# A change to a kernel

A Trainium2 kernel in Tile for eight cores. Each change is traced through the code before it is run; then its result is given, and at the end why.

## The inputs

From the reference program:

~~~python
kernel_name = 'mk_conv_preact_d1_conv_nchw256_e681e6'
_drawn_inputs = setup_float32
def setup_float32(seed: int = 0):
    np.random.seed(seed)
    _w = jnp.asarray
    def _rec_inputs():
        import jax
        import jax.numpy as jnp
        _gk = jax.random.key(0)
        x = 1.508e-05 + 1 * jax.random.normal(jax.random.fold_in(_gk, 1), (4, 256, 256, 256), jnp.float32)
        return x
    x = _rec_inputs()
    def _L0_conv_setup():
        import jax, jax.numpy as jnp
        import numpy as np
        N = 4
        C = 256
        H = 256
        W = 256
        P = 32
        W_GRAD = 0.5
        W_ACT = 0.5
        PROP = 0.5
        def _grad_mag(x):
            n, c, h, w = x.shape
            xf = x.reshape(n * c, 1, h, w)
            gx = jnp.array([[[[-1.0, 0.0, 1.0]]]], dtype=x.dtype)
            gy = jnp.array([[[[-1.0], [0.0], [1.0]]]], dtype=x.dtype)
            dn = ('NCHW', 'OIHW', 'NCHW')
            ex = jax.lax.conv_general_dilated(xf, gx, (1, 1), ((0, 0), (1, 1)), dimension_numbers=dn)
            ey = jax.lax.conv_general_dilated(xf, gy, (1, 1), ((1, 1), (0, 0)), dimension_numbers=dn)
            return (jnp.abs(ex) + jnp.abs(ey)).reshape(n, c, h, w)
        key = jax.random.key(0)
        x = jax.random.normal(key, (N, C, H, W), dtype=jnp.float32)
        return {'x': x}
    _L0_conv_all = _L0_conv_setup()
    _L0_conv_in = {k: v for k, v in _L0_conv_all.items() if k in ()}
    del _L0_conv_all
    return {
        "x": x,
    }
def setup_float32(seed=0):
    import zlib
    import numpy as np
    out = dict(_drawn_inputs(seed))
    spreads = {}
    factors = {}
    for name, (base, spread) in spreads.items():
        noise = np.random.default_rng([zlib.crc32(name.encode()), seed]).standard_normal(out[name].shape)
        drawn = base * np.exp(spread * noise) if base else spread * noise
        out[name] = jnp.asarray(drawn.astype(out[name].dtype))
    for name, factor in factors.items():
        out[name] = (out[name] * factor).astype(out[name].dtype)
    return out
def setup_inputs():
    return {k: jnp.asarray(v).astype(jnp.bfloat16) for k, v in setup_float32(0).items()}
~~~

## The kernel

This version passes the check below.

~~~python
from contextlib import ExitStack
import numpy as np
from concourse import mybir, bass
from concourse.libnrt import get_dma_mask_from_physical, PhysicalAddress, logical_to_physical_core_id
BF = mybir.dt.bfloat16
F32 = mybir.dt.float32
OP = mybir.AluOpType
AF = mybir.ActivationFunctionType
AX = mybir.AxisListType
ET = mybir.EngineType
N, C, H, W = 4, 256, 256, 256
NCORE = 8
SLOTS = 4
NEL = 8 * H * W
TINY = -1e-37
def input_shard_spec():
    return {}
def _consts():
    p = np.arange(128)
    c, hs = p // 16, p % 16
    h2, c2, pr2 = p // 64, (p // 8) % 8, p % 8
    cols = {}
    m64 = np.arange(64)
    pair = ((c[:, None] == m64 // 8) & ((hs // 2)[:, None] == m64 % 8)).astype(np.float32)
    cols["pair"] = pair
    cols["pos"] = 0.5 * pair
    cols["neg"] = -0.5 * pair
    cols["sht"] = ((p[:, None] == p[None, :] - 1) & (hs[None, :] != 0)).astype(np.float32)
    cols["shb"] = ((p[:, None] == p[None, :] + 1) & (hs[None, :] != 15)).astype(np.float32)
    for h in range(2):
        cols[f"exp{h}"] = (
            (h2[:, None] == h) & (c2[:, None] == c[None, :]) & (pr2[:, None] == (hs // 2)[None, :])
        ).astype(np.float32)
    nb = sum(v.shape[1] for v in cols.values())
    cols["edge"] = np.stack([hs == 0, hs == 15], 1).astype(np.float32)
    cols["dsel"] = ((h2 * 8 + c2)[:, None] == np.arange(16)[None, :]).astype(np.float32)
    cols["prsel"] = (pr2[:, None] == np.arange(8)[None, :]).astype(np.float32)
    cols["rep8"] = ((p[:, None] < 8) & (p[:, None] == pr2[None, :])).astype(np.float32)
    cols["idx"] = np.broadcast_to(np.arange(256, dtype=np.float32), (128, 256)).copy()
    off, o = {}, 0
    for k, v in cols.items():
        off[k] = (o, o + v.shape[1])
        o += v.shape[1]
    arr = np.concatenate(list(cols.values()), 1).astype(np.float32)
    cab = np.zeros((8, 128, 2), np.float32)
    for r in range(8):
        for q in range(2):
            cab[r, :, q] = 32 * r + 16 * q + 8 * h2 + c2
    return arr, off, nb, cab
def kernel(tc, ins, outs):
    nc = tc.nc
    x, out = ins["x"], outs[0]
    groups = [list(range(8))]
    arr, off, nb, cab = _consts()
    ctab = nc.inline_tensor(arr, name="ctab")
    cabt = nc.inline_tensor(cab, name="cabt")
    pid = nc.sync.partition_id()
    with ExitStack() as es:
        P = lambda name, bufs: es.enter_context(tc.sbuf_pool(name=name, bufs=bufs))
        PS = lambda name, bufs: es.enter_context(tc.psum_pool(name=name, bufs=bufs))
        cp = P("cp", 1)
        xp = P("xp", 8)
        mp = P("mp", 1)
        rp = P("rp", 2)
        sp = P("sp", 4)
        kp = P("kp", 2)
        psA, psX, psM, psR = PS("psA", 2), PS("psX", 2), PS("psM", 2), PS("psR", 2)
        es.enter_context(tc.manual_schedule())
        cf = cp.tile([128, arr.shape[1]], F32, name="cf")
        nc.sync.dma_start(out=cf[:], in_=ctab[:, :])
        cabs = cp.tile([128, 2], F32, name="cabs")
        nc.sync.dma_start(out=cabs[:], in_=cabt[bass.ds(pid, 1), :, :].rearrange("a p q -> (a p) q"))
        def load(n):
            tiles = []
            for s in range(SLOTS):
                xt = xp.tile([128, 16, W], BF, name="xt")
                nc.sync.dma_start(
                    out=xt[:].rearrange("p r w -> p (r w)"),
                    in_=x[n, bass.ds(pid * 32 + 8 * s, 8)].rearrange("c (hs r) w -> (c hs) (r w)", r=16),
                )
                tiles.append(xt)
            return tiles
        xts = {0: load(0)}
        cb = cp.tile([128, nb], BF, name="cb")
        nc.vector.tensor_copy(cb[:], cf[:, 0:nb])
        B = lambda k: cb[:, off[k][0]:off[k][1]]
        Fc = lambda k: cf[:, off[k][0]:off[k][1]]
        ones = cp.tile([128, 128], F32, name="ones")
        nc.gpsimd.memset(ones[:], 1.0)
        epsb = cp.tile([128, 1], F32, name="epsb")
        nc.gpsimd.memset(epsb[:], 1e-5)
        tie = cp.tile([128, 2, 256], F32, name="tie")
        for q in range(2):
            nc.vector.tensor_scalar(tie[:, q, :], Fc("idx"), cabs[:, q:q + 1], TINY, OP.is_lt, OP.mult)
        junk = cp.tile([128, 16 * W], BF, name="junk")
        def scores(n):
            st = {"rstd": [], "nmr": []}
            mine = kp.tile([8, 2, 128], F32, name="mine")
            for q in range(2):
                acc = psA.tile([128, 2, W], F32, name="acc")
                xs = psX.tile([128, 2, W], F32, name="xs")
                xsb = kp.tile([128, 2, W], F32, name="xsb")
                r2 = sp.tile([128, 8], F32, name="r2")
                mP = sp.tile([128, 2], F32, name="mP")
                for h in range(2):
                    s = 2 * q + h
                    xt = xts[n][s]
                    lo, hi = 64 * h, 64 * h + 64
                    ssq = sp.tile([128, 1], F32, name="ssq")
                    nc.scalar.activation(junk[:], xt[:].rearrange("p r w -> p (r w)"), AF.Square, accum_out=ssq[:])
                    for j in range(8):
                        nc.tensor.matmul(xs[lo:hi], B("pair"), xt[:, 2 * j:2 * j + 2, :], start=(j == 0), stop=(j == 7))
                    nc.scalar.copy(xsb[lo:hi], xs[lo:hi])
                    mx = mp.tile([128, 16, W], BF, name="mx")
                    my = mp.tile([128, 16, W], BF, name="my")
                    mm = mp.tile([128, 16, W], BF, name="mm")
                    nc.vector.tensor_reduce(r2[lo:hi], xsb[lo:hi].rearrange("p a (k w) -> p k a w", k=8), AX.XY, OP.add)
                    r2t = sp.tile([128, 1], F32, name="r2t")
                    nc.vector.tensor_reduce(r2t[lo:hi], r2[lo:hi], AX.X, OP.add)
                    stp = psM.tile([128, 512], F32, name="psm")
                    nc.tensor.matmul(stp[:, 0:1], ones[lo:hi, :], r2t[lo:hi], start=True, stop=True)
                    nc.tensor.matmul(stp[:, 1:2], ones[:], ssq[:], start=True, stop=True)
                    mv = sp.tile([128, 2], F32, name="mv")
                    nc.vector.tensor_scalar(mv[:], stp[:, 0:2], 1.0 / NEL, None, OP.mult)
                    nv = sp.tile([128, 1], F32, name="nv")
                    nc.vector.scalar_tensor_tensor(nv[:], mv[:, 0:1], mv[:, 0:1], mv[:, 1:2], OP.mult, OP.subtract)
                    nc.vector.tensor_scalar(nv[:], nv[:], 0.0, None, OP.min)
                    sd = sp.tile([128, 1], F32, name="sd")
                    nc.scalar.activation(sd[:], nv[:], AF.Sqrt, bias=epsb[:], scale=-1.0)
                    m16 = sp.tile([128, 1], BF, name="m16")
                    nc.vector.tensor_copy(m16[:], mv[:, 0:1])
                    m16f = sp.tile([128, 1], F32, name="m16f")
                    nc.vector.tensor_copy(m16f[:], m16[:])
                    em = sp.tile([128, 2], F32, name="em")
                    nc.vector.tensor_scalar(em[:], Fc("edge"), m16f[:], None, OP.mult)
                    rstd = kp.tile([128, 1], F32, name=f"rstd{s}")
                    nc.vector.reciprocal(rstd[:], sd[:])
                    nmr = kp.tile([128, 1], F32, name=f"nmr{s}")
                    nc.vector.tensor_scalar(nmr[:], mv[:, 0:1], rstd[:], -1.0, OP.mult, OP.mult)
                    st["rstd"].append(rstd)
                    st["nmr"].append(nmr)
                    nc.gpsimd.tensor_copy(mP[lo:hi, 0:1], m16f[lo:hi])
                    nc.gpsimd.tensor_copy(mP[lo:hi, 1:2], rstd[lo:hi])
                    shp = psM.tile([128, 512], F32, name="psm")
                    nc.tensor.matmul(shp[:, 0:256], B("sht"), xt[:, 15, :], start=True, stop=True)
                    nc.tensor.matmul(shp[:, 256:512], B("shb"), xt[:, 0, :], start=True, stop=True)
                    hal = kp.tile([128, 2, W], BF, name="hal")
                    for e in range(2):
                        nc.scalar.activation(hal[:, e, :], shp[:, 256 * e:256 * e + 256], AF.Identity, bias=em[:, e:e + 1])
                    nc.vector.tensor_tensor(mx[:, :, 0:254], xt[:, :, 0:254], xt[:, :, 2:256], OP.max)
                    nc.vector.tensor_tensor(my[:, 1:15, :], xt[:, 0:14, :], xt[:, 2:16, :], OP.max)
                    nc.vector.tensor_tensor(my[:, 0, :], hal[:, 0, :], xt[:, 1, :], OP.max)
                    nc.vector.tensor_tensor(my[:, 15, :], xt[:, 14, :], hal[:, 1, :], OP.max)
                    nc.vector.tensor_scalar(mm[:], xt[:], m16f[:], None, OP.max)
                    A = acc[lo:hi]
                    mms = []
                    for j in range(1, 7):
                        mms.append((A, "pair", my[:, 2 * j:2 * j + 2, :]))
                    for j in range(8):
                        mms.append((A[:, :, 1:255], "pair", mx[:, 2 * j:2 * j + 2, 0:254]))
                    mms.append((A, "pos", xt[:, 0:16:15, :]))
                    for j in (0, 7):
                        mms.append((A, "pair", my[:, 2 * j:2 * j + 2, :]))
                    mms.append((A, "neg", hal[:]))
                    for j in range(8):
                        mms.append((A, "pair", mm[:, 2 * j:2 * j + 2, :]))
                    for j in range(8):
                        mms.append((A[:, :, 0:256:255], "pair", mm[:, 2 * j:2 * j + 2, 1:255:253]))
                    for i, (o, wk, r) in enumerate(mms):
                        nc.tensor.matmul(o, B(wk), r, start=(i == 0), stop=(i == len(mms) - 1), skip_group_check=True)
                r1 = sp.tile([128, 8], F32, name="r1")
                nc.vector.tensor_reduce(r1[:], acc[:].rearrange("p a (k w) -> p k a w", k=8), AX.XY, OP.add)
                f = sp.tile([128, 2, 9], F32, name="f")
                m16x = sp.tile([128, 2], F32, name="m16x")
                nc.vector.tensor_scalar(m16x[:, 0:1], mP[:, 0:1], 16.0, None, OP.mult)
                nc.vector.tensor_scalar(m16x[:, 1:2], mP[:, 0:1], 1024.0, None, OP.mult)
                nc.vector.tensor_tensor(f[:, :, 1:8], xsb[:, :, 31:224:32], xsb[:, :, 32:225:32], OP.subtract)
                nc.vector.tensor_scalar(f[:, :, 0:1], xsb[:, :, 0:1], -1.0, m16x[:, 0:1], OP.mult, OP.add)
                nc.vector.tensor_scalar(f[:, :, 8:9], xsb[:, :, 255:256], m16x[:, 0:1], None, OP.subtract)
                d = sp.tile([128, 9], F32, name="d")
                nc.vector.tensor_tensor(d[:], f[:, 0, :], f[:, 1, :], OP.add)
                hb = sp.tile([128, 8], F32, name="hb")
                nc.vector.tensor_tensor(hb[:], d[:, 0:8], d[:, 1:9], OP.subtract)
                t1 = sp.tile([128, 8], F32, name="t1")
                nc.vector.scalar_tensor_tensor(t1[:], r2[:], -5.0, hb[:], OP.mult, OP.subtract)
                nc.vector.scalar_tensor_tensor(t1[:], r1[:], 2.0, t1[:], OP.mult, OP.add)
                S = kp.tile([128, 8], F32, name=f"S{q}")
                nc.vector.tensor_scalar(S[:], t1[:], m16x[:, 1:2], mP[:, 1:2], OP.subtract, OP.mult)
                st[f"S{q}"] = S
                rd = sp.tile([128, 16, 8], F32, name="rd")
                nc.vector.tensor_tensor(
                    rd[:], S[:].unsqueeze(1).broadcast_to([128, 16, 8]),
                    Fc("dsel").unsqueeze(2).broadcast_to([128, 16, 8]), OP.mult)
                gp = psM.tile([128, 512], F32, name="psm")
                nc.tensor.matmul(gp[0:8, 0:128], Fc("prsel"), rd[:].rearrange("p a b -> p (a b)"), start=True, stop=True)
                nc.scalar.copy(mine[:, q, :], gp[0:8, 0:128])
            st["mine"] = mine
            return st
        def exchange(st):
            every = kp.tile([8, NCORE, 256], F32, name="every")
            with tc.collective(replica_groups=groups, shared_outs=[every[:]], sems=1) as cc:
                (rs,) = cc.sems
                inc = cc.remote_dma_broadcast_einops(
                    every[:], st["mine"][:].rearrange("p a b -> p (a b)"), remote_sem=rs, repeat="R p f -> S p R f")
                cc.wait_inc(rs, inc, acquire=[every[:]])
            st["every"] = every
        def apply(n, st):
            ev = st["every"][:].rearrange("p r (c k) -> p k (r c)", k=8)
            cnt = kp.tile([128, 2, 8], F32, name="cnt")
            jr = sp.tile([128, 256], BF, name="jr")
            for k2 in range(4):
                R = psR.tile([128, 2, 256], F32, name="R")
                nc.tensor.matmul(R[:], Fc("rep8")[0:8, :], ev[:, 2 * k2:2 * k2 + 2, :], start=True, stop=True)
                for kk in range(2):
                    k = 2 * k2 + kk
                    for q in range(2):
                        nc.vector.scalar_tensor_tensor(
                            jr[:], R[:, kk, :], st[f"S{q}"][:, k:k + 1], tie[:, q, :],
                            OP.subtract, OP.is_gt, accum_out=cnt[:, q, k:k + 1])
            mk = kp.tile([128, 2, 8], BF, name="mk")
            nc.vector.tensor_scalar(mk[:], cnt[:], 127.5, None, OP.is_lt)
            for s in range(SLOTS):
                q, h = s // 2, s % 2
                ep = psM.tile([128, 512], F32, name="psm")
                nc.tensor.matmul(ep[:, 0:8], B(f"exp{h}"), mk[:, q, :], start=True, stop=True)
                ab = sp.tile([128, 2, 8], F32, name="ab")
                nc.vector.tensor_scalar(ab[:, 0, :], ep[:, 0:8], st["rstd"][s][:], 1.0, OP.mult, OP.add)
                nc.vector.tensor_scalar(ab[:, 1, :], ep[:, 0:8], st["nmr"][s][:], None, OP.mult)
                xt = xts[n][s]
                for k in range(8):
                    v = xt[:, :, 32 * k:32 * k + 32]
                    nc.vector.tensor_scalar(v, v, ab[:, 0, k:k + 1], ab[:, 1, k:k + 1], OP.mult, OP.add)
        def own_store(n):
            for s in range(SLOTS):
                nc.sync.dma_start(
                    out=out[n, 8 * s:8 * s + 8].rearrange("c (hs r) w -> (c hs) (r w)", r=16),
                    in_=xts[n][s][:].rearrange("p r w -> p (r w)"), cond=(pid == 0))
        def rounds(n, lst):
            for j in lst:
                s, hf = j // 2, j % 2
                recv = rp.tile([128, 7, 8 * W], BF, name="recv")
                src = xts[n][s]
                with tc.collective(replica_groups=groups, shared_outs=[recv[:]], sems=1,
                                   alternate_barrier_sems=True) as cc:
                    (rs,) = cc.sems
                    for arm in tc.SwitchCoreId([ET.Pool], n=128):
                        r = arm.logical % 8
                        base = arm.logical - r
                        if r == 0:
                            cc.wait_entry_barrier(synchronizes=[])
                            tot = sum(
                                bin(get_dma_mask_from_physical(logical_to_physical_core_id(base + t), int(arm))).count("1")
                                for t in range(1, 8))
                            cc.wait_inc(rs, tot, acquire=[recv[:]])
                        else:
                            tp = logical_to_physical_core_id(base)
                            pa = PhysicalAddress.from_phys(tp)
                            cc.remote_dma(
                                recv[:, r - 1, :], src[:, 8 * hf:8 * hf + 8, :].rearrange("p r w -> p (r w)"),
                                remote_sem=rs, pid=pa.pnc, routing_id=pa.rid,
                                dma_engine_mask=get_dma_mask_from_physical(int(arm), tp))
                ov = out[n].rearrange("(r s c) (hs f rr) w -> r s f (c hs) (rr w)", r=8, s=4, hs=16, f=2)
                nc.sync.dma_start(
                    out=ov[1:8, s, hf].rearrange("r p e -> p r e"), in_=recv[:], cond=(pid == 0))
        sts = {}
        sts[0] = scores(0)
        exchange(sts[0])
        xts[1] = load(1)
        apply(0, sts[0])
        for n in range(N):
            own_store(n)
            if n + 1 < N:
                sts[n + 1] = scores(n + 1)
            rounds(n, range(0, 4))
            if n + 1 < N:
                exchange(sts[n + 1])
                apply(n + 1, sts[n + 1])
            rounds(n, range(4, 8))
            if n + 2 < N:
                xts[n + 2] = load(n + 2)
~~~

## The check

Each version is built for the chip and then run in the instruction-level simulator with its race detector on. The run must end, and the outputs must be finite and agree with the reference within bounds. A version can fail by a data race, a semaphore race, a deadlock, NaN or inf, wrong values, a read of memory that it has not written, or a refusal by the build. The simulator fills memory that was never written with NaN and refuses most reads of bytes that still belong to an earlier tile. Tile gives a tile its slot at its first write; tiles of one tag take their slots in the order in which the code first writes them, while other ready work may be reordered; a deadlock over slots is found when the kernel is built.

## Change 1, to the kernel above

~~~diff
--- before.py
+++ after.py
@@ -11,6 +11,7 @@
 N, C, H, W = 4, 256, 256, 256
 NCORE = 8
 SLOTS = 4
+NRING = 3
 NEL = 8 * H * W
 TINY = -1e-37
 def input_shard_spec():
@@ -31,12 +32,12 @@
         cols[f"exp{h}"] = (
             (h2[:, None] == h) & (c2[:, None] == c[None, :]) & (pr2[:, None] == (hs // 2)[None, :])
         ).astype(np.float32)
+    cols["idx"] = np.broadcast_to(np.arange(256, dtype=np.float32), (128, 256)).copy()
     nb = sum(v.shape[1] for v in cols.values())
     cols["edge"] = np.stack([hs == 0, hs == 15], 1).astype(np.float32)
     cols["dsel"] = ((h2 * 8 + c2)[:, None] == np.arange(16)[None, :]).astype(np.float32)
     cols["prsel"] = (pr2[:, None] == np.arange(8)[None, :]).astype(np.float32)
     cols["rep8"] = ((p[:, None] < 8) & (p[:, None] == pr2[None, :])).astype(np.float32)
-    cols["idx"] = np.broadcast_to(np.arange(256, dtype=np.float32), (128, 256)).copy()
     off, o = {}, 0
     for k, v in cols.items():
         off[k] = (o, o + v.shape[1])
@@ -52,7 +53,8 @@
     x, out = ins["x"], outs[0]
     groups = [list(range(8))]
     arr, off, nb, cab = _consts()
-    ctab = nc.inline_tensor(arr, name="ctab")
+    cbt = nc.inline_tensor(arr[:, :nb].astype(mybir.dt.np(BF)), name="cbt")
+    cft = nc.inline_tensor(np.ascontiguousarray(arr[:, nb:]), name="cft")
     cabt = nc.inline_tensor(cab, name="cabt")
     pid = nc.sync.partition_id()
     with ExitStack() as es:
@@ -60,132 +62,172 @@
         PS = lambda name, bufs: es.enter_context(tc.psum_pool(name=name, bufs=bufs))
         cp = P("cp", 1)
         xp = P("xp", 8)
-        mp = P("mp", 1)
-        rp = P("rp", 2)
-        sp = P("sp", 4)
+        mp = P("mp", 2)
+        rp = P("rp", NRING)
+        sp = P("sp", 2)
         kp = P("kp", 2)
         psA, psX, psM, psR = PS("psA", 2), PS("psX", 2), PS("psM", 2), PS("psR", 2)
         es.enter_context(tc.manual_schedule())
-        cf = cp.tile([128, arr.shape[1]], F32, name="cf")
-        nc.sync.dma_start(out=cf[:], in_=ctab[:, :])
+        def load(n, s):
+            xt = xp.tile([128, 16, W], BF, name="xt")
+            nc.sync.dma_start(
+                out=xt[:].rearrange("p r w -> p (r w)"),
+                in_=x[n, bass.ds(pid * 32 + 8 * s, 8)].rearrange("c (hs r) w -> (c hs) (r w)", r=16),
+            )
+            return xt
+        xts = {0: [load(0, s) for s in range(2)]}
+        cb = cp.tile([128, nb], BF, name="cb")
+        nc.scalar.dma_start(out=cb[:], in_=cbt[:, :])
+        cf = cp.tile([128, arr.shape[1] - nb], F32, name="cf")
+        nc.scalar.dma_start(out=cf[:], in_=cft[:, :])
         cabs = cp.tile([128, 2], F32, name="cabs")
         nc.sync.dma_start(out=cabs[:], in_=cabt[bass.ds(pid, 1), :, :].rearrange("a p q -> (a p) q"))
-        def load(n):
-            tiles = []
-            for s in range(SLOTS):
-                xt = xp.tile([128, 16, W], BF, name="xt")
-                nc.sync.dma_start(
-                    out=xt[:].rearrange("p r w -> p (r w)"),
-                    in_=x[n, bass.ds(pid * 32 + 8 * s, 8)].rearrange("c (hs r) w -> (c hs) (r w)", r=16),
-                )
-                tiles.append(xt)
-            return tiles
-        xts = {0: load(0)}
-        cb = cp.tile([128, nb], BF, name="cb")
-        nc.vector.tensor_copy(cb[:], cf[:, 0:nb])
+        xts[0] += [load(0, s) for s in range(2, 4)]
+        xts[1] = [load(1, s) for s in range(4)]
         B = lambda k: cb[:, off[k][0]:off[k][1]]
-        Fc = lambda k: cf[:, off[k][0]:off[k][1]]
-        ones = cp.tile([128, 128], F32, name="ones")
-        nc.gpsimd.memset(ones[:], 1.0)
-        epsb = cp.tile([128, 1], F32, name="epsb")
-        nc.gpsimd.memset(epsb[:], 1e-5)
-        tie = cp.tile([128, 2, 256], F32, name="tie")
+        Fc = lambda k: cf[:, off[k][0] - nb:off[k][1] - nb]
+        inv = cp.tile([128, 128], F32, name="inv")
+        nc.gpsimd.memset(inv[:], 1.0 / NEL)
+        warm = cp.tile([128, 1], F32, name="warm")
+        nc.scalar.activation(warm[:], inv[:, 0:1], AF.Sqrt)
+        tie = cp.tile([128, 2, 256], BF, name="tie")
         for q in range(2):
-            nc.vector.tensor_scalar(tie[:, q, :], Fc("idx"), cabs[:, q:q + 1], TINY, OP.is_lt, OP.mult)
+            nc.vector.tensor_scalar(tie[:, q, :], B("idx"), cabs[:, q:q + 1], TINY, OP.is_lt, OP.mult)
         junk = cp.tile([128, 16 * W], BF, name="junk")
+        def mmseq(seq):
+            for o, wk, r, st, sp_ in seq:
+                nc.tensor.matmul(o, B(wk), r, start=st, stop=sp_, skip_group_check=True)
+        def zipped(a, b):
+            r = []
+            for i in range(max(len(a), len(b))):
+                r += a[i:i + 1] + b[i:i + 1]
+            mmseq(r)
         def scores(n):
-            st = {"rstd": [], "nmr": []}
+            st = {"sv": []}
             mine = kp.tile([8, 2, 128], F32, name="mine")
+            pr = []
             for q in range(2):
-                acc = psA.tile([128, 2, W], F32, name="acc")
-                xs = psX.tile([128, 2, W], F32, name="xs")
-                xsb = kp.tile([128, 2, W], F32, name="xsb")
-                r2 = sp.tile([128, 8], F32, name="r2")
+                pr.append(dict(
+                    acc=psA.tile([128, 2, W], F32, name="acc"), xs=psX.tile([128, 2, W], F32, name="xs"),
+                    xsb=kp.tile([128, 2, W], F32, name="xsb"), r2t=kp.tile([128, 1], F32, name="r2t"),
+                    ssq=kp.tile([128, 2], F32, name="ssq")))
+            half = lambda s: (64 * (s % 2), 64 * (s % 2) + 64)
+            def sq(s):
+                nc.scalar.activation(junk[:], xts[n][s][:].rearrange("p r w -> p (r w)"), AF.Square,
+                                     accum_out=pr[s // 2]["ssq"][:, s % 2:s % 2 + 1])
+            def xc(s):
+                lo, hi = half(s)
+                d = pr[s // 2]
+                nc.scalar.activation(d["xsb"][lo:hi], d["xs"][lo:hi], AF.Copy, accum_out=d["r2t"][lo:hi])
+            def xs_mm(s):
+                lo, hi = half(s)
+                return [(pr[s // 2]["xs"][lo:hi], "pair", xts[n][s][:, 2 * j:2 * j + 2, :], j == 0, j == 7) for j in range(8)]
+            def mx(s):
+                xt = xts[n][s]
+                t = mp.tile([128, 16, W], BF, name="m")
+                nc.vector.tensor_tensor(t[:, :, 0:254], xt[:, :, 0:254], xt[:, :, 2:256], OP.max)
+                lo, hi = half(s)
+                A = pr[s // 2]["acc"][lo:hi]
+                return [(A[:, :, 1:255], "pair", t[:, 2 * j:2 * j + 2, 0:254], j == 0, False) for j in range(8)]
+            def my(s):
+                xt = xts[n][s]
+                t = mp.tile([128, 16, W], BF, name="m")
+                nc.vector.tensor_tensor(t[:, 1:15, :], xt[:, 0:14, :], xt[:, 2:16, :], OP.max)
+                lo, hi = half(s)
+                A = pr[s // 2]["acc"][lo:hi]
+                return [(A, "pair", t[:, 1 + 2 * j:3 + 2 * j, :], False, False) for j in range(7)]
+            def stats_mm(q):
+                d = pr[q]
+                stp = psM.tile([128, 512], F32, name="psm")
+                for h in range(2):
+                    nc.tensor.matmul(stp[:, h:h + 1], inv[64 * h:64 * h + 64, :], d["r2t"][64 * h:64 * h + 64],
+                                     start=True, stop=True)
+                nc.tensor.matmul(stp[:, 2:4], inv[:], d["ssq"][:], start=True, stop=True)
+                d["stp"] = stp
+            def stats(q):
+                d = pr[q]
+                mv = kp.tile([128, 4], F32, name="mv")
+                nc.vector.tensor_copy(mv[:], d["stp"][:, 0:4])
+                em = kp.tile([128, 2, 2], F32, name="em")
+                nc.vector.tensor_tensor(em[:], mv[:, 0:2].unsqueeze(2).broadcast_to([128, 2, 2]),
+                                        Fc("edge").unsqueeze(1).broadcast_to([128, 2, 2]), OP.mult)
+                nv = kp.tile([128, 2], F32, name="nv")
+                nc.vector.tensor_tensor(nv[:], mv[:, 0:2], mv[:, 0:2], OP.mult)
+                nc.vector.tensor_tensor(nv[:], mv[:, 2:4], nv[:], OP.subtract)
+                nc.vector.tensor_scalar(nv[:], nv[:], 0.0, 1e-5, OP.max, OP.add)
+                d["mv"], d["em"], d["nv"] = mv, em, nv
+            def shift(s):
+                shp = psM.tile([128, 512], F32, name="psm")
+                xt = xts[n][s]
+                nc.tensor.matmul(shp[:, 0:256], B("sht"), xt[:, 15, :], start=True, stop=True)
+                nc.tensor.matmul(shp[:, 256:512], B("shb"), xt[:, 0, :], start=True, stop=True)
+                return shp
+            def halo(s, shp):
+                d = pr[s // 2]
+                hal = sp.tile([128, 2, W], BF, name="hal")
+                for e in range(2):
+                    nc.scalar.activation(hal[:, e, :], shp[:, 256 * e:256 * e + 256], AF.Identity,
+                                         bias=d["em"][:, s % 2, e:e + 1])
+                return hal
+            def sqrt(q):
+                d = pr[q]
+                sd = kp.tile([128, 2], F32, name="sd")
+                nc.scalar.activation(sd[:], d["nv"][:], AF.Sqrt)
+                d["sd"] = sd
+            def ed(s, hal):
+                xt = xts[n][s]
+                t = sp.tile([128, 2, W], BF, name="ed")
+                nc.vector.tensor_tensor(t[:], hal[:], xt[:, 1:15:13, :], OP.max)
+                lo, hi = half(s)
+                A = pr[s // 2]["acc"][lo:hi]
+                return [(A, "pair", t[:], False, False), (A, "pos", xt[:, 0:16:15, :], False, False),
+                        (A, "neg", hal[:], False, False)]
+            def mm(s):
+                xt = xts[n][s]
+                t = mp.tile([128, 16, W], BF, name="m")
+                nc.vector.tensor_scalar(t[:], xt[:], pr[s // 2]["mv"][:, s % 2:s % 2 + 1], None, OP.max)
+                lo, hi = half(s)
+                A = pr[s // 2]["acc"][lo:hi]
+                return ([(A, "pair", t[:, 2 * j:2 * j + 2, :], False, False) for j in range(8)]
+                        + [(A[:, :, 0:256:255], "pair", t[:, 2 * j:2 * j + 2, 1:255:253], False, j == 7) for j in range(8)])
+            def pretail(q):
+                d = pr[q]
+                mv = d["mv"]
+                sv = kp.tile([128, 2, 3], F32, name=f"sv{q}")
+                m16 = sp.tile([128, 2], BF, name="m16")
+                nc.vector.tensor_copy(m16[:], mv[:, 0:2])
+                nc.vector.tensor_copy(sv[:, :, 0], m16[:])
+                nc.vector.reciprocal(sv[:, :, 1], d["sd"][:])
+                nc.vector.scalar_tensor_tensor(sv[:, :, 2], mv[:, 0:2], -1.0, sv[:, :, 1], OP.mult, OP.mult)
+                st["sv"].append(sv)
                 mP = sp.tile([128, 2], F32, name="mP")
                 for h in range(2):
-                    s = 2 * q + h
-                    xt = xts[n][s]
-                    lo, hi = 64 * h, 64 * h + 64
-                    ssq = sp.tile([128, 1], F32, name="ssq")
-                    nc.scalar.activation(junk[:], xt[:].rearrange("p r w -> p (r w)"), AF.Square, accum_out=ssq[:])
-                    for j in range(8):
-                        nc.tensor.matmul(xs[lo:hi], B("pair"), xt[:, 2 * j:2 * j + 2, :], start=(j == 0), stop=(j == 7))
-                    nc.scalar.copy(xsb[lo:hi], xs[lo:hi])
-                    mx = mp.tile([128, 16, W], BF, name="mx")
-                    my = mp.tile([128, 16, W], BF, name="my")
-                    mm = mp.tile([128, 16, W], BF, name="mm")
-                    nc.vector.tensor_reduce(r2[lo:hi], xsb[lo:hi].rearrange("p a (k w) -> p k a w", k=8), AX.XY, OP.add)
-                    r2t = sp.tile([128, 1], F32, name="r2t")
-                    nc.vector.tensor_reduce(r2t[lo:hi], r2[lo:hi], AX.X, OP.add)
-                    stp = psM.tile([128, 512], F32, name="psm")
-                    nc.tensor.matmul(stp[:, 0:1], ones[lo:hi, :], r2t[lo:hi], start=True, stop=True)
-                    nc.tensor.matmul(stp[:, 1:2], ones[:], ssq[:], start=True, stop=True)
-                    mv = sp.tile([128, 2], F32, name="mv")
-                    nc.vector.tensor_scalar(mv[:], stp[:, 0:2], 1.0 / NEL, None, OP.mult)
-                    nv = sp.tile([128, 1], F32, name="nv")
-                    nc.vector.scalar_tensor_tensor(nv[:], mv[:, 0:1], mv[:, 0:1], mv[:, 1:2], OP.mult, OP.subtract)
-                    nc.vector.tensor_scalar(nv[:], nv[:], 0.0, None, OP.min)
-                    sd = sp.tile([128, 1], F32, name="sd")
-                    nc.scalar.activation(sd[:], nv[:], AF.Sqrt, bias=epsb[:], scale=-1.0)
-                    m16 = sp.tile([128, 1], BF, name="m16")
-                    nc.vector.tensor_copy(m16[:], mv[:, 0:1])
-                    m16f = sp.tile([128, 1], F32, name="m16f")
-                    nc.vector.tensor_copy(m16f[:], m16[:])
-                    em = sp.tile([128, 2], F32, name="em")
-                    nc.vector.tensor_scalar(em[:], Fc("edge"), m16f[:], None, OP.mult)
-                    rstd = kp.tile([128, 1], F32, name=f"rstd{s}")
-                    nc.vector.reciprocal(rstd[:], sd[:])
-                    nmr = kp.tile([128, 1], F32, name=f"nmr{s}")
-                    nc.vector.tensor_scalar(nmr[:], mv[:, 0:1], rstd[:], -1.0, OP.mult, OP.mult)
-                    st["rstd"].append(rstd)
-                    st["nmr"].append(nmr)
-                    nc.gpsimd.tensor_copy(mP[lo:hi, 0:1], m16f[lo:hi])
-                    nc.gpsimd.tensor_copy(mP[lo:hi, 1:2], rstd[lo:hi])
-                    shp = psM.tile([128, 512], F32, name="psm")
-                    nc.tensor.matmul(shp[:, 0:256], B("sht"), xt[:, 15, :], start=True, stop=True)
-                    nc.tensor.matmul(shp[:, 256:512], B("shb"), xt[:, 0, :], start=True, stop=True)
-                    hal = kp.tile([128, 2, W], BF, name="hal")
-                    for e in range(2):
-                        nc.scalar.activation(hal[:, e, :], shp[:, 256 * e:256 * e + 256], AF.Identity, bias=em[:, e:e + 1])
-                    nc.vector.tensor_tensor(mx[:, :, 0:254], xt[:, :, 0:254], xt[:, :, 2:256], OP.max)
-                    nc.vector.tensor_tensor(my[:, 1:15, :], xt[:, 0:14, :], xt[:, 2:16, :], OP.max)
-                    nc.vector.tensor_tensor(my[:, 0, :], hal[:, 0, :], xt[:, 1, :], OP.max)
-                    nc.vector.tensor_tensor(my[:, 15, :], xt[:, 14, :], hal[:, 1, :], OP.max)
-                    nc.vector.tensor_scalar(mm[:], xt[:], m16f[:], None, OP.max)
-                    A = acc[lo:hi]
-                    mms = []
-                    for j in range(1, 7):
-                        mms.append((A, "pair", my[:, 2 * j:2 * j + 2, :]))
-                    for j in range(8):
-                        mms.append((A[:, :, 1:255], "pair", mx[:, 2 * j:2 * j + 2, 0:254]))
-                    mms.append((A, "pos", xt[:, 0:16:15, :]))
-                    for j in (0, 7):
-                        mms.append((A, "pair", my[:, 2 * j:2 * j + 2, :]))
-                    mms.append((A, "neg", hal[:]))
-                    for j in range(8):
-                        mms.append((A, "pair", mm[:, 2 * j:2 * j + 2, :]))
-                    for j in range(8):
-                        mms.append((A[:, :, 0:256:255], "pair", mm[:, 2 * j:2 * j + 2, 1:255:253]))
-                    for i, (o, wk, r) in enumerate(mms):
-                        nc.tensor.matmul(o, B(wk), r, start=(i == 0), stop=(i == len(mms) - 1), skip_group_check=True)
-                r1 = sp.tile([128, 8], F32, name="r1")
-                nc.vector.tensor_reduce(r1[:], acc[:].rearrange("p a (k w) -> p k a w", k=8), AX.XY, OP.add)
+                    nc.vector.tensor_copy(mP[64 * h:64 * h + 64, :], sv[64 * h:64 * h + 64, h, 0:2])
+                xsb = d["xsb"]
+                r2 = sp.tile([128, 8], F32, name="r2")
+                nc.vector.tensor_reduce(r2[:], xsb[:].rearrange("p a (k w) -> p k a w", k=8), AX.XY, OP.add)
                 f = sp.tile([128, 2, 9], F32, name="f")
-                m16x = sp.tile([128, 2], F32, name="m16x")
+                m16x = sp.tile([128, 3], F32, name="m16x")
                 nc.vector.tensor_scalar(m16x[:, 0:1], mP[:, 0:1], 16.0, None, OP.mult)
                 nc.vector.tensor_scalar(m16x[:, 1:2], mP[:, 0:1], 1024.0, None, OP.mult)
+                nc.vector.tensor_scalar(m16x[:, 2:3], mP[:, 1:2], 2.0, None, OP.mult)
                 nc.vector.tensor_tensor(f[:, :, 1:8], xsb[:, :, 31:224:32], xsb[:, :, 32:225:32], OP.subtract)
                 nc.vector.tensor_scalar(f[:, :, 0:1], xsb[:, :, 0:1], -1.0, m16x[:, 0:1], OP.mult, OP.add)
                 nc.vector.tensor_scalar(f[:, :, 8:9], xsb[:, :, 255:256], m16x[:, 0:1], None, OP.subtract)
-                d = sp.tile([128, 9], F32, name="d")
-                nc.vector.tensor_tensor(d[:], f[:, 0, :], f[:, 1, :], OP.add)
+                dd = sp.tile([128, 9], F32, name="d")
+                nc.vector.tensor_tensor(dd[:], f[:, 0, :], f[:, 1, :], OP.add)
                 hb = sp.tile([128, 8], F32, name="hb")
-                nc.vector.tensor_tensor(hb[:], d[:, 0:8], d[:, 1:9], OP.subtract)
+                nc.vector.tensor_tensor(hb[:], dd[:, 0:8], dd[:, 1:9], OP.subtract)
                 t1 = sp.tile([128, 8], F32, name="t1")
                 nc.vector.scalar_tensor_tensor(t1[:], r2[:], -5.0, hb[:], OP.mult, OP.subtract)
-                nc.vector.scalar_tensor_tensor(t1[:], r1[:], 2.0, t1[:], OP.mult, OP.add)
+                nc.vector.tensor_scalar(t1[:], t1[:], m16x[:, 1:2], mP[:, 1:2], OP.subtract, OP.mult)
+                d["t1"], d["m16x"] = t1, m16x
+            def tail(q):
+                d = pr[q]
+                r1 = sp.tile([128, 8], F32, name="r1")
+                nc.vector.tensor_reduce(r1[:], d["acc"][:].rearrange("p a (k w) -> p k a w", k=8), AX.XY, OP.add)
                 S = kp.tile([128, 8], F32, name=f"S{q}")
-                nc.vector.tensor_scalar(S[:], t1[:], m16x[:, 1:2], mP[:, 1:2], OP.subtract, OP.mult)
+                nc.vector.scalar_tensor_tensor(S[:], r1[:], d["m16x"][:, 2:3], d["t1"][:], OP.mult, OP.add)
                 st[f"S{q}"] = S
                 rd = sp.tile([128, 16, 8], F32, name="rd")
                 nc.vector.tensor_tensor(
@@ -194,10 +236,62 @@
                 gp = psM.tile([128, 512], F32, name="psm")
                 nc.tensor.matmul(gp[0:8, 0:128], Fc("prsel"), rd[:].rearrange("p a b -> p (a b)"), start=True, stop=True)
                 nc.scalar.copy(mine[:, q, :], gp[0:8, 0:128])
+            sq(0)
+            mmseq(xs_mm(0))
+            xc(0)
+            g_x0 = mx(0)
+            g_y0 = my(0)
+            sq(1)
+            zipped(g_x0, xs_mm(1))
+            mmseq(g_y0)
+            xc(1)
+            g_x1 = mx(1)
+            g_y1 = my(1)
+            sq(2)
+            zipped(g_x1, xs_mm(2))
+            xc(2)
+            stats_mm(0)
+            mmseq(g_y1)
+            stats(0)
+            sh0, sh1 = shift(0), shift(1)
+            hal0, hal1 = halo(0, sh0), halo(1, sh1)
+            sqrt(0)
+            sq(3)
+            g_x2 = mx(2)
+            g_y2 = my(2)
+            zipped(g_x2, xs_mm(3))
+            xc(3)
+            stats_mm(1)
+            g_e0 = ed(0, hal0)
+            g_m0 = mm(0)
+            mmseq(g_y2)
+            mmseq(g_e0 + g_m0)
+            g_e1 = ed(1, hal1)
+            g_m1 = mm(1)
+            mmseq(g_e1)
+            stats(1)
+            sh2, sh3 = shift(2), shift(3)
+            hal2, hal3 = halo(2, sh2), halo(3, sh3)
+            sqrt(1)
+            g_x3 = mx(3)
+            mmseq(g_m1)
+            g_y3 = my(3)
+            mmseq(g_x3)
+            g_e2 = ed(2, hal2)
+            g_m2 = mm(2)
+            mmseq(g_y3)
+            mmseq(g_e2)
+            g_e3 = ed(3, hal3)
+            g_m3 = mm(3)
+            zipped(g_e3 + g_m3, g_m2)
+            pretail(0)
+            pretail(1)
+            tail(0)
+            tail(1)
             st["mine"] = mine
             return st
         def exchange(st):
-            every = kp.tile([8, NCORE, 256], F32, name="every")
+            every = cp.tile([8, NCORE, 256], F32, name=f"every")
             with tc.collective(replica_groups=groups, shared_outs=[every[:]], sems=1) as cc:
                 (rs,) = cc.sems
                 inc = cc.remote_dma_broadcast_einops(
@@ -221,60 +315,62 @@
             nc.vector.tensor_scalar(mk[:], cnt[:], 127.5, None, OP.is_lt)
             for s in range(SLOTS):
                 q, h = s // 2, s % 2
+                sv = st["sv"][q]
                 ep = psM.tile([128, 512], F32, name="psm")
                 nc.tensor.matmul(ep[:, 0:8], B(f"exp{h}"), mk[:, q, :], start=True, stop=True)
                 ab = sp.tile([128, 2, 8], F32, name="ab")
-                nc.vector.tensor_scalar(ab[:, 0, :], ep[:, 0:8], st["rstd"][s][:], 1.0, OP.mult, OP.add)
-                nc.vector.tensor_scalar(ab[:, 1, :], ep[:, 0:8], st["nmr"][s][:], None, OP.mult)
+                nc.vector.tensor_scalar(ab[:, 0, :], ep[:, 0:8], sv[:, h, 1:2], 1.0, OP.mult, OP.add)
+                nc.vector.tensor_scalar(ab[:, 1, :], ep[:, 0:8], sv[:, h, 2:3], None, OP.mult)
                 xt = xts[n][s]
                 for k in range(8):
                     v = xt[:, :, 32 * k:32 * k + 32]
                     nc.vector.tensor_scalar(v, v, ab[:, 0, k:k + 1], ab[:, 1, k:k + 1], OP.mult, OP.add)
-        def own_store(n):
-            for s in range(SLOTS):
-                nc.sync.dma_start(
-                    out=out[n, 8 * s:8 * s + 8].rearrange("c (hs r) w -> (c hs) (r w)", r=16),
-                    in_=xts[n][s][:].rearrange("p r w -> p (r w)"), cond=(pid == 0))
-        def rounds(n, lst):
-            for j in lst:
-                s, hf = j // 2, j % 2
-                recv = rp.tile([128, 7, 8 * W], BF, name="recv")
-                src = xts[n][s]
-                with tc.collective(replica_groups=groups, shared_outs=[recv[:]], sems=1,
-                                   alternate_barrier_sems=True) as cc:
-                    (rs,) = cc.sems
-                    for arm in tc.SwitchCoreId([ET.Pool], n=128):
-                        r = arm.logical % 8
-                        base = arm.logical - r
-                        if r == 0:
-                            cc.wait_entry_barrier(synchronizes=[])
-                            tot = sum(
-                                bin(get_dma_mask_from_physical(logical_to_physical_core_id(base + t), int(arm))).count("1")
-                                for t in range(1, 8))
-                            cc.wait_inc(rs, tot, acquire=[recv[:]])
-                        else:
-                            tp = logical_to_physical_core_id(base)
-                            pa = PhysicalAddress.from_phys(tp)
-                            cc.remote_dma(
-                                recv[:, r - 1, :], src[:, 8 * hf:8 * hf + 8, :].rearrange("p r w -> p (r w)"),
-                                remote_sem=rs, pid=pa.pnc, routing_id=pa.rid,
-                                dma_engine_mask=get_dma_mask_from_physical(int(arm), tp))
-                ov = out[n].rearrange("(r s c) (hs f rr) w -> r s f (c hs) (rr w)", r=8, s=4, hs=16, f=2)
-                nc.sync.dma_start(
-                    out=ov[1:8, s, hf].rearrange("r p e -> p r e"), in_=recv[:], cond=(pid == 0))
-        sts = {}
-        sts[0] = scores(0)
+        def own_store(n, s):
+            nc.sync.dma_start(
+                out=out[n, 8 * s:8 * s + 8].rearrange("c (hs r) w -> (c hs) (r w)", r=16),
+                in_=xts[n][s][:].rearrange("p r w -> p (r w)"), cond=(pid == 0))
+        def round_(n, s, hf):
+            recv = rp.tile([128, 7, 8 * W], BF, name="recv")
+            src = xts[n][s]
+            k = 8 * n + 2 * s + hf
+            with tc.collective(replica_groups=groups, shared_outs=[recv[:]], sems=1,
+                               alternate_barrier_sems=True, stream=f"ring{k % NRING}") as cc:
+                (rs,) = cc.sems
+                for arm in tc.SwitchCoreId([ET.Pool], n=128):
+                    r = arm.logical % 8
+                    base = arm.logical - r
+                    if r == 0:
+                        cc.wait_entry_barrier(synchronizes=[])
+                        tot = sum(
+                            bin(get_dma_mask_from_physical(logical_to_physical_core_id(base + t), int(arm))).count("1")
+                            for t in range(1, 8))
+                        cc.wait_inc(rs, tot, acquire=[recv[:]])
+                    else:
+                        tp = logical_to_physical_core_id(base)
+                        pa = PhysicalAddress.from_phys(tp)
+                        cc.remote_dma(
+                            recv[:, r - 1, :], src[:, 8 * hf:8 * hf + 8, :].rearrange("p r w -> p (r w)"),
+                            remote_sem=rs, pid=pa.pnc, routing_id=pa.rid,
+                            dma_engine_mask=get_dma_mask_from_physical(int(arm), tp))
+            ov = out[n].rearrange("(r s c) (hs f rr) w -> r s f (c hs) (rr w)", r=8, s=4, hs=16, f=2)
+            nc.sync.dma_start(
+                out=ov[1:8, s, hf].rearrange("r p e -> p r e"), in_=recv[:], cond=(pid == 0))
+        sts = {0: scores(0)}
         exchange(sts[0])
-        xts[1] = load(1)
         apply(0, sts[0])
         for n in range(N):
-            own_store(n)
             if n + 1 < N:
-                sts[n + 1] = scores(n + 1)
-            rounds(n, range(0, 4))
-            if n + 1 < N:
-                exchange(sts[n + 1])
-                apply(n + 1, sts[n + 1])
-            rounds(n, range(4, 8))
+                sts[n + 1] = scores(n + 1) if n == 0 else sts[n + 1]
+            nxt = []
+            for s in range(SLOTS):
+                own_store(n, s)
+                round_(n, s, 0)
+                round_(n, s, 1)
+                if n + 2 < N:
+                    nxt.append(load(n + 2, s))
+                if s == 1 and n + 1 < N:
+                    exchange(sts[n + 1])
+                    apply(n + 1, sts[n + 1])
             if n + 2 < N:
-                xts[n + 2] = load(n + 2)
+                xts[n + 2] = nxt
+                sts[n + 2] = scores(n + 2)
~~~

### Trace

1. Hunks in order.
- `NRING = 3` is added. `idx` moves before `nb`, so it goes into the bf16 block.
- `ctab` is split into `cbt` and `cft`.
- Pools: `mp` 1 to 2, `rp` 2 to 3, `sp` 4 to 2. The three `mp` tags become one tag `m`.
- Loads become per slot, and `xts[1]` is loaded early. Constants are loaded on the scalar queue.
- `ones` becomes `inv`, `epsb` goes, `warm` is new, `tie` is bf16.
- `scores` is rewritten as a software pipeline. `stats_mm` puts both halves into one `stp` bank.
- `every` moves from `kp` (2 slots) to `cp` (1 slot).
- `apply` reads `sv`. `round_` gets `stream=f"ring{k % NRING}"`. The main loop is reordered.

2. Constants. `nb` = 64·3 + 128·4 + 256 = 960, and `cf` has 2 + 16 + 8 + 128 = 154 columns. `Fc` subtracts `nb`, and the remaining `Fc` names (`edge`, `dsel`, `prsel`, `rep8`) all lie past 960. `B("idx")` holds 0..255, exact in bf16. TINY is a normal bf16 number, and `tie` only needs its sign and smallness. The new DMAs write `cb` and `cf` before any read. Closed.

3. Space per partition: xt 65536, m 16384, recv 3·28672 = 86016, junk 8192, every 8192, constants about 4.1 KiB, xsb and mine 6144, hal, ed, jr and rd 6144, small tiles about 2 KiB. The sum is near 198 KiB against about 208. PSUM is 4 pools · 2 = 8 banks. It fits.

4. Tag `m`, two slots, first writes in order x0, y0, x1, y1, x2, y2, m0, m1, x3, y3, m2, m3. Is each slot's last reader issued earlier?
- x1 needs x0: `zipped(g_x0, xs_mm(1))` precedes `mx(1)`.
- y1 needs y0: `mmseq(g_y0)` precedes it.
- m0 needs x2: `zipped(g_x2, xs_mm(3))` precedes it. m1 needs y2: `mmseq(g_y2)` precedes it.
- y3 needs m1: `mmseq(g_m1)` stands just before `my(3)`. m3 needs y3: `mmseq(g_y3)` precedes it.

No cycle. `hal` and `ed` also have two slots: hal2 comes after `mmseq(g_e1)`, when both first users are issued. `psm` runs stp0, shp0, shp1, stp1, shp2, shp3, gp0, gp1, and each reader two places back is already in the code, for example `stats(1)` before shp3.

5. Does `acc` start correctly? The first matmul is now `A[:, :, 1:255]` with `j == 0`, so columns 0 and 255 are not written by the starter. The Trainium skill's PSUM page says a first matmul clears written-bits for the whole 2 KiB bank on the quadrants it writes. `my` later writes full rows with start False: columns 0 and 255 are overwritten, the others add. The halves lie in different quadrants, so the start of h=1 spares h=0. Rows 1..14 come from `1 + 2 * j` for j = 0..6, and rows 0 and 15 from `ed`, with `xt[:, 1:15:13, :]` = rows 1 and 14. Closed.

6. Arithmetic. `inv` is 1/524288, an exact power of two. `mm` uses the fp32 mean, but its output rounds to bf16, and rounding is monotone, so max(x, m) rounded equals max(x, rounded m). The halo edge is zero plus bias, rounded the same way. The variance is E[x²] − mean², clamped, plus 1e-5. S = r1·2·rstd + (−5·r2 − hb − 1024·m)·rstd, the old expression expanded. `mP` is filled half by half from `sv[.., h, 0:2]` after both columns exist. Closed.

7. `stats_mm`:
`nc.tensor.matmul(stp[:, h:h + 1], inv[64 * h:64 * h + 64, :], d["r2t"][64 * h:64 * h + 64], start=True, stop=True)` for h = 0 and 1.
- h=0 contracts partitions 0-63, so its row tile starts at 0. It writes `stp` column 0 on all 128 partitions.
- h=1 contracts partitions 64-127, so its row tile starts at 64. It writes column 1 of the same bank on the same four quadrants.
- Both have 64 rows, one tiling mode, issued back to back with nothing between.

Does anything order the two PSUM writes? The columns are disjoint, but the Trainium skill's PSUM page measures a collision per bank and quadrant for two TensorE writes from different row tiles, with silently wrong sums at one or two columns. It leaves the synchronisation to software. Tile gives two TensorE instructions queue order only, which does not suffice across row tiles: row tiles run concurrently in the array.

The earlier code had one 64-row matmul per `stp` tile, since each h took its own `psm` slot, followed by a 128-row matmul that uses every row. Two different row tiles never met in one bank. Now they do, for q=0 and q=1, in every `scores`. The `r2t` waits are met before h=0 starts, because h=1's half was written by `xc(1)` well before `stats_mm(0)`, which follows `xc(2)`. For q=1, `xc(3)` is the last producer and gates only h=1, possibly separating the pair. At q=0 nothing separates it. This stays open as an unordered bank conflict.

8. Other pairs on PE. `zipped` interleaves column tiles: output partitions 0-63 and 64-127 with K = 128, the same rows, different quadrants. That is permitted. The `shp` matmuls use all 128 rows. `rep8` has 8 rows, with one matmul per bank.

9. `every` with one slot: `apply(n)` issues all its reads of `ev` before `exchange(sts[n+1])`, and `shared_outs` ties the peers' writes to the slot being free. Exchanges occur once per image, in the same order on all cores.

10. Rounds. k = 8n + 2s + hf runs 0..31, and the slot of `recv` and the stream both go as k mod 3, so round 3 shares ring0 and slot 0 with round 0. Core 0's store of round 0 comes before round 3 in code. The barrier internals are not printed; nothing visible crosses.

11. Loop. n=0 computes scores(1), and scores(2) follows the loads of image 2. n=1 uses `sts[2]` and makes scores(3). n=3 makes none. `load(n + 2, s)` takes the slot of `xts[n][s]` after its store and both rounds. No cycle, and nothing is read before it is written.

12. Weighing: spaces, slots, formulas and loop order close. The one open place is step 7, met in the first `scores` on every core: two row tiles write one PSUM bank with only issue order between them. The forecast is a PSUM bank conflict reported as a race. The remaining doubt is whether the race detector models row-tile concurrency.

Verdict before the run: it fails with a data race (chance of passing: 36 in 100).

### Result

The version failed with a data race.

~~~text
concourse.bass_interp.WorkerRaceCondition: Worker process crashed during simulation: 1 (exit code 1), 2 (exit code 1), 3 (exit code 1), 4 (exit code 1), 5 (exit code 1), 6 (exit code 1), 7 (exit code 1), 8 (exit code 1)
Worker 1 raised bass_rust.PsumBankConflict: PSUM bank conflict (core 0): PE WRITE(psm_230) and the earlier PE WRITE(psm_230) both use PSUM bank 4, partitions 0-31, and nothing orders them: the earlier instruction is PE instruction #95 and engine PE is only synchronized with PE instructions through #48. PSUM collision: two Tensor Engine matmuls from different row tiles (stationary operands at SBUF partitions 0 and 64, tiling mode 64x128) write the same PSUM bank quadrant (partitions 0-127 and 0-127) without ordering. The PE array runs different row tiles of one tiling mode concurrently; on trn2 [cut]
Prior Instruction I-231 :  PE Matmult out=[dt.float32@psm_230_set:[[512, 128], [1, 1]]] in=[dt.float32@r2t_162_set:[[1, 64], [1, 1]], dt.float32@inv_150_set:[[128, 64], [1, 128]]] start_tensor_calc=True stop_tensor_calc=True tile_size=(64, 128) tile_position=(0, 0)  layer=timed_kernel
Current Instruction I-232 :  PE Matmult wait:S[Activation_88]>=5 out=[dt.float32@psm_230_set+1:[[512, 128], [1, 1]]] in=[dt.float32@r2t_162_set+64:[[1, 64], [1, 1]], dt.float32@inv_150_set+8192:[[128, 64], [1, 128]]] start_tensor_calc=True stop_tensor_calc=True tile_size=(64, 128) tile_position=(64, 0)  layer=timed_kernel
Prior Instruction Traceback:
File "kernel.py", line 358, in kernel
sts = {0: scores(0)}
File "kernel.py", line 253, in scores
stats_mm(0)
File "kernel.py", line 143, in stats_mm
nc.tensor.matmul(stp[:, h:h + 1], inv[64 * h:64 * h + 64, :], d["r2t"][64 * h:64 * h + 64],
~~~

## Trying a fix

Step 7 found this fault: `psm_230` is the first `stp`, I-231 and I-232 are its h=0 and h=1 matmuls at tile positions (0, 0) and (64, 0), in bank 4. A repair must give each half its own bank; no other printed pair repeats the slip.

~~~diff
--- before.py
+++ after.py
@@ -139,14 +139,16 @@
             def stats_mm(q):
                 d = pr[q]
-                stp = psM.tile([128, 512], F32, name="psm")
+                d["stp"] = []
                 for h in range(2):
-                    nc.tensor.matmul(stp[:, h:h + 1], inv[64 * h:64 * h + 64, :], d["r2t"][64 * h:64 * h + 64],
+                    stp = psM.tile([128, 512], F32, name="psm")
+                    nc.tensor.matmul(stp[:, 0:1], inv[64 * h:64 * h + 64, :], d["r2t"][64 * h:64 * h + 64],
                                      start=True, stop=True)
-                nc.tensor.matmul(stp[:, 2:4], inv[:], d["ssq"][:], start=True, stop=True)
-                d["stp"] = stp
+                    nc.tensor.matmul(stp[:, 1:2], inv[:], d["ssq"][:, h:h + 1], start=True, stop=True)
+                    d["stp"].append(stp)
             def stats(q):
                 d = pr[q]
                 mv = kp.tile([128, 4], F32, name="mv")
-                nc.vector.tensor_copy(mv[:], d["stp"][:, 0:4])
+                for h in range(2):
+                    nc.vector.tensor_copy(mv[:, h:4:2], d["stp"][h][:, 0:2])
                 em = kp.tile([128, 2, 2], F32, name="em")
                 nc.vector.tensor_tensor(em[:], mv[:, 0:2].unsqueeze(2).broadcast_to([128, 2, 2]),
~~~

Each bank now receives one 64-row and one 128-row matmul, the pattern of the passing kernel. `mv` keeps means in columns 0 and 1, squares in 2 and 3. Tag `psm` now runs two `stp`, two `shp`, twice, then two `gp`; every reader two places back precedes the next writer, so no slot cycle appears. PSUM stays at eight banks. The main doubt is the rounds on three streams, which the early stop left unrun. Chance of passing: 73 in 100.

The patched version passed the check.

The run confirms that with each half's `stp` in its own slot the detector reports nothing, and that the rounds on three streams pass; the patched version was not run on a chip. The patch cures the fault. "A repair must give each half its own bank" is too strict: ordering the two writes would also meet the rule. Given up: the shared `stp` tile, and `shp0` now waits for the first `stp` copy. No other place needs mending.

## Why change 1 failed

The deciding rule is on the Trainium skill's PSUM page and in the message: different row tiles of one tiling mode may not write one bank and quadrant at the same time, and software must order them. Queue order does not.

A chip could be harmed: the page measured silently wrong sums at one or two columns per matmul, and these write one each. In the passing kernel each half took its own `psm` tile, whose only other matmul used all 128 rows.

The trace in hindsight. Step 7 decided it, with the right pair and rule. One sentence there, on the earlier kernel, is false: "Two different row tiles never met in one bank." `psM` has two slots, and the passing kernel's tiles alternate `stp`, `shp` for each h, then `gp` after two of them. So the h=0 and h=1 `stp` tiles, two places apart, share a slot; the intervening reader of the first (`tensor_scalar` into `mv`) and the slot's release ordered them. The true fact is that two different row tiles of one tiling mode never met there unordered. The clause before it, "each h took its own `psm` slot", slips in the same way: each h took its own tile, not its own slot. The patched version rests on the same order wherever its `stp` tiles reuse a slot.

The sentence that the `r2t` waits are met before h=0 starts is not shown: it argues from code order across two engines, while the message shows I-232 (h=1) carrying an Activation wait of its own and I-231 (h=0) carrying none. That wait does not order the two PE writes. The remark that q=1 might be separated by `xc(3)` is a guess; the message names only the `stats_mm(0)` pair. The result settles step 12's doubt: the detector does model row-tile concurrency. Step 10 left the barrier internals open; the patched version leaves those rounds unchanged and passed.

To carry over. When matmuls that contract fewer than 128 partitions write one PSUM bank, check whether their operands lie in different row tiles (here at partitions 0 and 64) and whether their outputs share a quadrant. If both hold and the matmuls run in one tiling mode, the writes must be ordered or moved apart; disjoint columns and queue order do not make them safe.
